# A change to a kernel

A Trainium2 kernel in Tile. Each change is traced through the code before it is run; then its result is given, and at the end why.

## The inputs

From the reference program:

~~~python
kernel_name = 'mk_rec_standalone_d1_rec_eca47e'
def setup_inputs(seed: int = 0):
    np.random.seed(seed)
    _w = jnp.asarray
    def _rec_inputs():
        import jax
        import jax.numpy as jnp
        _rk = jax.random.key(seed)
        r_x = -0.000520686 + 1.00062 * jax.random.normal(jax.random.fold_in(_rk, 1), (4096, 32, 16), jnp.float32)
        return r_x
    r_x = _rec_inputs()
    def _L0_rec_setup():
        import jax, jax.numpy as jnp
        import numpy as np
        EPS = 1e-05
        ROWS, FIELDS, EMB = (4096, 32, 16)
        def _batchnorm(h, gamma, beta):
            mean = jnp.mean(h, axis=(0, 2), keepdims=True)
            var = jnp.var(h, axis=(0, 2), keepdims=True)
            return (h - mean) * jax.lax.rsqrt(var + EPS) * gamma[None, :, None] + beta[None, :, None]
        def _cin_layer(out, x, W, b, gamma, beta):
            r, _, e = x.shape
            h = jnp.einsum('rne,rfe->rnfe', out, x).reshape(r, -1, e)
            h = jnp.einsum('rce,oc->roe', h, W) + b[None, :, None]
            return _batchnorm(h, gamma, beta)
        key = jax.random.key(seed)
        k = jax.random.split(key, 5)
        x = jax.random.normal(k[0], (ROWS, FIELDS, EMB), dtype=jnp.float32)
        W1 = jax.random.normal(k[1], (128, 1024), dtype=jnp.float32) * (1.0 / np.sqrt(1024))
        b1 = jax.random.normal(k[2], (128,), dtype=jnp.float32) * 0.01
        W2 = jax.random.normal(k[3], (128, 2048), dtype=jnp.float32) * (1.0 / np.sqrt(2048))
        b2 = jax.random.normal(k[4], (128,), dtype=jnp.float32) * 0.01
        g1 = jnp.ones((128,), jnp.float32)
        beta1 = jnp.zeros((128,), jnp.float32)
        g2 = jnp.ones((128,), jnp.float32)
        beta2 = jnp.zeros((128,), jnp.float32)
        return {'x': x, 'W1': W1, 'b1': b1, 'g1': g1, 'beta1': beta1, 'W2': W2, 'b2': b2, 'g2': g2, 'beta2': beta2}
    _L0_rec_all = _L0_rec_setup()
    _L0_rec_in = {k: v for k, v in _L0_rec_all.items() if k in ('W1', 'b1', 'g1', 'beta1', 'W2', 'b2', 'g2', 'beta2', )}
    del _L0_rec_all
    return {
        "r_x": r_x,
        "L0_rec_W1": _L0_rec_in["W1"],
        "L0_rec_b1": _L0_rec_in["b1"],
        "L0_rec_g1": _L0_rec_in["g1"],
        "L0_rec_beta1": _L0_rec_in["beta1"],
        "L0_rec_W2": _L0_rec_in["W2"],
        "L0_rec_b2": _L0_rec_in["b2"],
        "L0_rec_g2": _L0_rec_in["g2"],
        "L0_rec_beta2": _L0_rec_in["beta2"],
    }
~~~

## The kernel

This version passes the check below.

~~~python
from contextlib import ExitStack
import concourse.bass as bass
import concourse.tile as tile
from concourse import mybir
from concourse._compat import with_exitstack
FP = mybir.dt.float32
BF = mybir.dt.bfloat16
AF = mybir.ActivationFunctionType
ALU = mybir.AluOpType
AX = mybir.AxisListType
P = 128
ROWS, FIELDS, EMB = 4096, 32, 16
SITES = ROWS * EMB
T = 1024
NT = SITES // T
BLK = 512
KEEP = 64
EPS = 1e-5
OFF_A, OFF_B, OFF_D = (1, 1), (0, 5), (18, -3)
XROWS = 50
SB = 8
PARTS = [(0, 3), (48, 3), (96, 2)]
FIRST1, LAST1 = [512, 512], [512, 512]
FIRST2, LAST2 = [256, 256, 512], [512, 256, 256]
def fields(off):
    return [
        (off[0] + (2 * gh + gl) * off[1] + i) % FIELDS
        for gh in range(2) for i in range(FIELDS) for gl in range(2)
    ]
def pairs():
    a, b, d = (fields(o) for o in (OFF_A, OFF_B, OFF_D))
    c = b[64:] + b[:64]
    return [list(zip(*xy)) for xy in ((a, b), (a, d), (c, d), (b, d))]
SQUARES = next(m for m, c in enumerate(pairs()) if any(n == f for n, f in c))
def segments(first, last):
    found = []
    for t in range(NT):
        c = 0
        for w in first if t == 0 else last if t == NT - 1 else [T]:
            found.append((t, c, w))
            c += w
    return found
def blocks(w):
    return [slice(k, min(k + BLK, w)) for k in range(0, w, BLK)]
@with_exitstack
def tile_cin(ctx: ExitStack, tc: tile.TileContext, x, w1, w2, wl, bn, sel, out):
    nc = tc.nc
    const = ctx.enter_context(tc.tile_pool(name="const", bufs=1))
    dram = ctx.enter_context(tc.tile_pool(name="dram", bufs=1, space=bass.MemoryType.DRAM))
    psum = ctx.enter_context(tc.tile_pool(name="psum", bufs=4, space=bass.MemoryType.PSUM))
    xpool = ctx.enter_context(tc.tile_pool(name="xpool", bufs=4))
    rpool = ctx.enter_context(tc.tile_pool(name="rpool", bufs=9))
    ppool = ctx.enter_context(tc.tile_pool(name="ppool", bufs=2))
    qpool = ctx.enter_context(tc.tile_pool(name="qpool", bufs=4))
    zpool = ctx.enter_context(tc.tile_pool(name="zpool", bufs=5))
    ctx.enter_context(tc.manual_schedule())
    def ctile(name, shape, dtype=FP):
        return const.tile(shape, dtype, tag=name, name=name)
    def xat(t, row, col, dims):
        return bass.AP(x.tensor, x.offset + (t * XROWS + row) * T + col, dims)
    w1_sb = ctile("w1", [P, 4, P])
    w1m_sb = ctile("w1m", [P, 4, P])
    small = ctile("small", [P, 10 + SB])
    w2_sb = ctile("w2", [P, 16, P])
    sel_sb = ctile("sel", [KEEP, P + 8])
    wl1_sb = ctile("wl1", [P, P], BF)
    wl2_sb = ctile("wl2", [P, SB, P], BF)
    d1 = const.tile([P, ROWS // 2], FP, tag="d", name="d1")
    columns = [small[:, k : k + 1] for k in range(10 + SB)]
    (b1, g1, beta1, b2, g2, beta2, unequal), part, mine = columns[:7], columns[7:10], columns[10:]
    def pair_weights(m):
        if m == SQUARES:
            nc.vector.scalar_tensor_tensor(
                w1_sb[:, m, :], w1m_sb[:, m, :], unequal, w1_sb[:, m, :], ALU.mult, ALU.add
            )
        else:
            nc.vector.tensor_tensor(w1_sb[:, m, :], w1_sb[:, m, :], w1m_sb[:, m, :], ALU.add)
    def split(value, first, second, third, rest):
        nc.scalar.copy(first, value)
        nc.vector.tensor_tensor(rest, value, first, ALU.subtract)
        yield
        nc.scalar.copy(second, rest)
        nc.vector.tensor_tensor(third, rest, second, ALU.subtract)
        yield
    def leftover_weights():
        wl_sb = rpool.tile([P, T], FP, tag="r", name="wl")[:, : 4 * P].rearrange("p (a b c) -> p a b c", a=2, b=2)
        nc.gpsimd.dma_start(wl_sb, wl)
        yield
        w = rpool.tile([P, T], FP, tag="r", name="wlw")[:, : 2 * P].rearrange("p (a c) -> p a c", a=2)
        rest = rpool.tile([P, T], FP, tag="r", name="wlr")[:, : 2 * P].rearrange("p (a c) -> p a c", a=2)
        p = qpool.tile([P, T], BF, tag="q", name="wlp")[:, : 6 * P].rearrange("p (k a c) -> p k a c", k=3, a=2)
        nc.vector.tensor_tensor(w, wl_sb[:, :, 0, :], wl_sb[:, :, 1, :], ALU.add)
        yield from split(w, p[:, 0], p[:, 1], p[:, 2], rest)
        nc.vector.tensor_scalar(wl1_sb, p[:, 0, 0], part[0], None, ALU.mult)
        for k in (1, 2):
            nc.vector.scalar_tensor_tensor(wl1_sb, p[:, k, 0], part[k], wl1_sb, ALU.mult, ALU.add)
        for g in range(SB):
            nc.vector.tensor_scalar(wl2_sb[:, g, :], p[:, 2, 1], mine[g], None, ALU.mult)
        yield
    count = {}
    def statistics(ps, w, stats):
        for b in blocks(w):
            n = count.get(id(stats), 0)
            nc.vector.bn_stats(stats[:, n, :], ps[:, b])
            count[id(stats)] = n + 1
    def sums(d, row, h):
        w = h.shape[1]
        nc.vector.tensor_reduce(
            d[:, row : row + w // EMB], h.rearrange("p (r e) -> p r e", e=EMB), AX.X, ALU.add
        )
    def batchnorm(stats, bias, gamma, beta, l, between):
        mv, ve, sd, r, rg, c, mean = (
            ctile(f"{n}{l}", [P, 2 if n == "mv" else 1]) for n in ("mv", "ve", "sd", "r", "rg", "c", "mean")
        )
        ss = ctile(f"ss{l}", [P, 3])
        nc.vector.bn_aggr(mv, stats.rearrange("p a b -> p (a b)"))
        nc.vector.tensor_scalar(ve, mv[:, 1:2], EPS, None, ALU.add)
        nc.scalar.activation(sd, ve, AF.Sqrt)
        nc.vector.tensor_scalar(mean, mv[:, 0:1], bias, -1.0, ALU.add, ALU.mult)
        between()
        nc.vector.reciprocal(r, sd)
        nc.vector.tensor_scalar(c, r, r, ve, ALU.mult, ALU.mult)
        nc.vector.tensor_scalar(rg, r, gamma, None, ALU.mult)
        nc.vector.tensor_scalar(c, c, -0.5, 1.5, ALU.mult, ALU.add)
        nc.vector.tensor_tensor(ss[:, 0:1], rg, c, ALU.mult)
        nc.vector.scalar_tensor_tensor(ss[:, 1:2], mean, ss[:, 0:1], beta, ALU.mult, ALU.add)
        return ss
    h = [dram.tile([KEEP, T], FP, tag=f"h{t}", name=f"h{t}") for t in range(NT)]
    segs = segments(FIRST1, LAST1)
    N = len(segs)
    stats1 = const.tile([P, sum(len(blocks(w)) for *_, w in segs), 6], FP, tag="stats", name="stats1")
    xs, zs, pss, ls, ps3, qs, ds = {}, {}, {}, {}, {}, {}, {}
    def load1(s):
        t, c0, w = segs[s]
        xt = xs[s] = xpool.tile([P, 4, T], FP, tag="x", name="xt")
        for k, off in ((0, OFF_A), (2, OFF_B), (3, OFF_D)):
            for gh in range(2):
                nc.sync.dma_start(
                    xt[KEEP * gh : KEEP * (gh + 1), k, :w],
                    xat(t, off[0] + 2 * gh * off[1], c0, [[T, FIELDS], [off[1] * T, 2], [1, w]]),
                )
    def load_leftover(t, c0, w):
        ls[t, c0] = [rpool.tile([P, T], FP, tag="r", name="l") for _ in range(2)]
        for k, l in enumerate(ls[t, c0]):
            nc.sync.dma_start(l[:, :w], xat(t, 16 * k, c0, [[XROWS * T, SB], [T, 16], [1, w]]))
    def leftover(t, c0, w):
        if t not in ps3:
            ps3[t] = ppool.tile([P, 3, T], BF, tag="p3", name="p3")
        p3 = ps3[t][:, :, c0 : c0 + w]
        l, m = (one[:, :w] for one in ls.pop((t, c0)))
        nc.vector.tensor_tensor(l, l, m, ALU.mult)
        yield from split(l, p3[:, 0], p3[:, 1], p3[:, 2], m)
    def spread(s):
        t, c0, w = segs[s]
        q = qs[s] = qpool.tile([P, T], BF, tag="q", name="q")
        g = 16 * (t % SB)
        for k, (row, copies) in enumerate(PARTS):
            src = ps3[t - t % SB][g : g + 16, k, c0 : c0 + w]
            nc.sync.dma_start(
                q[row : row + 16 * copies, :w], src.unsqueeze(1).to_broadcast([16, copies, w])
            )
    def turn(s):
        xt, w = xs[s], segs[s][2]
        nc.scalar.copy(xt[:KEEP, 1, :w], xt[KEEP:, 2, :w])
        nc.scalar.copy(xt[KEEP:, 1, :w], xt[:KEEP, 2, :w])
    def products1(s):
        xt, w = xs.pop(s), segs[s][2]
        zs[s] = []
        for u, (one, two) in enumerate(((0, slice(2, 4)), (3, slice(1, 3)))):
            z = zpool.tile([P, 2, T], FP, tag="z", name="z")
            if s == 0:
                for k in range(2):
                    pair_weights(2 * u + k)
                    nc.vector.tensor_tensor(z[:, k, :w], xt[:, one, :w], xt[:, two, :w][:, k, :], ALU.mult)
            else:
                nc.vector.tensor_tensor(
                    z[:, :, :w], xt[:, one, :w].unsqueeze(1).to_broadcast([P, 2, w]), xt[:, two, :w], ALU.mult
                )
            zs[s] += [z[:, 0, :], z[:, 1, :]]
    def matmul1(s):
        ps = pss[s] = psum.tile([P, T], FP, tag="ps", name="ps")
        for b in blocks(segs[s][2]):
            for m, z in enumerate(zs[s]):
                nc.tensor.matmul(ps[:, b], w1_sb[:, m, :], z[:, b], start=(m == 0), stop=False)
        del zs[s]
    def matmul1_leftover(s):
        t, c0, w = segs[s]
        ps, q, p3 = pss[s], qs.pop(s), ps3[t - t % SB][:, 2, c0 : c0 + w]
        for b in blocks(w):
            nc.tensor.matmul(ps[:, b], wl1_sb, q[:, b], start=False, stop=False)
            nc.tensor.matmul(ps[:, b], wl2_sb[:, t % SB, :], p3[:, b], start=False, stop=True)
    def finish1(s):
        t, c0, w = segs[s]
        ps = pss.pop(s)
        statistics(ps, w, stats1)
        kt = rpool.tile([P, T], FP, tag="r", name="kt")
        nc.scalar.activation(kt[:KEEP, :w], ps[:KEEP, :w], AF.Identity, bias=b1[:KEEP])
        nc.gpsimd.dma_start(h[t][:, c0 : c0 + w], kt[:KEEP, :w])
        half, odd = t // 2, t % 2
        if not odd and c0 == 0:
            ds[half] = rpool.tile([P, T], FP, tag="r", name="dt")
        nc.scalar.activation(
            ds[half][KEEP * odd : KEEP * (odd + 1), c0 : c0 + w], ps[KEEP:, :w], AF.Identity, bias=b1[KEEP:]
        )
    def sums1(s):
        t, c0, w = segs[s]
        if t % 2 and c0 + w == T:
            sums(d1, t // 2 * (T // EMB), ds.pop(t // 2))
    segs2 = segments(FIRST2, LAST2)
    N2 = len(segs2)
    bs, rs = {}, {}
    def load2(s):
        t, c0, w = segs2[s]
        bs[s] = xpool.tile([P, 4, T], FP, tag="x", name="b")
        nc.sync.dma_start(bs[s][:, :, :w], xat(t, 0, c0, [[0, 16], [T, FIELDS], [1, w]]))
        for i in range(4):
            r = rs[s, i] = rpool.tile([P, T], FP, tag="r", name="r")
            src = h[t][16 * i : 16 * (i + 1), c0 : c0 + w]
            nc.sync.dma_start(r[:, :w], src.unsqueeze(1).to_broadcast([16, 8, w]))
    one = ctile("one", [P, 1])
    nc.vector.memset(one, 1.0)
    nc.scalar.activation(one, one, AF.Sqrt)
    nc.gpsimd.dma_start(w1_sb[:, 0, :], w1[0, :, 0, :])
    nc.gpsimd.dma_start(w1m_sb[:, 0, :], w1[1, :, 0, :])
    nc.gpsimd.dma_start(w1_sb[:, 1:, :], w1[0, :, 1:, :])
    nc.gpsimd.dma_start(w1m_sb[:, 1:, :], w1[1, :, 1:, :])
    nc.gpsimd.dma_start(small, bn)
    weights = leftover_weights()
    next(weights)
    lead = len(FIRST1)
    load1(0)
    load_leftover(*segs[0])
    load1(1)
    load_leftover(*segs[1])
    turn(0)
    products1(0)
    parts = [leftover(*segs[s]) for s in range(lead)]
    for _ in range(3):
        next(weights, None)
        next(parts[0], None)
    spread(0)
    turn(1)
    products1(1)
    list(parts[1])
    spread(1)
    load1(2)
    turn(2)
    parts = iter(())
    for s in range(N):
        t, c0, w = segs[s]
        if s + 3 < N:
            load1(s + 3)
        if t % SB == 2 and t + 6 < NT:
            load_leftover(t + 6, 0, T)
            parts = leftover(t + 6, 0, T)
        if s >= 1 and s + 2 < N:
            spread(s + 2)
        if s == 0:
            spread(2)
        if 12 <= t < 20:
            m = 2 * (t - 12)
            nc.sync.dma_start(w2_sb[:, m : m + 2, :], w2[:, m : m + 2, :])
        if t == 20:
            nc.sync.dma_start(sel_sb, sel)
        if s == N - 2:
            load2(0)
        if s >= 1 and s + 2 < N:
            turn(s + 2)
        if s >= 1 and s + 1 < N:
            products1(s + 1)
        if t % SB in (3, 4, 5):
            next(parts, None)
        matmul1(s)
        if s + 1 == lead:
            for k in range(lead):
                matmul1_leftover(k)
        elif s >= lead:
            matmul1_leftover(s)
        if s >= 1:
            finish1(s - 1)
            sums1(s - 1)
    finish1(N - 1)
    ss1 = batchnorm(stats1, b1, g1, beta1, 1, lambda: sums1(N - 1))
    ssm = ctile("ssm", [KEEP, 4, 2])
    nc.vector.tensor_tensor(
        ssm,
        ss1[:KEEP, 0:2].unsqueeze(1).to_broadcast([KEEP, 4, 2]),
        sel_sb[:, P:].rearrange("p (i k) -> p i k", k=2),
        ALU.mult,
    )
    ps_ss = psum.tile([P, T], FP, tag="ps", name="ps_ss")
    nc.tensor.matmul(ps_ss[:, :8], sel_sb[:, :P], ssm.rearrange("p i k -> p (i k)"), start=True, stop=True)
    ssa = ctile("ssa", [P, 4, 2])
    nc.vector.tensor_copy(ssa.rearrange("p i k -> p (i k)"), ps_ss[:, :8])
    def normalize(s, i):
        r, w = rs[s, i], segs2[s][2]
        nc.scalar.activation(r[:, :w], r[:, :w], AF.Identity, scale=ssa[:, i, 0:1], bias=ssa[:, i, 1:2])
    def unit2(s, i, g):
        w = segs2[s][2]
        ps, r, b = pss[s], rs[s, i], bs[s]
        z = zpool.tile([P, 2, T], FP, tag="z", name="z")
        nc.vector.tensor_tensor(
            z[:, :, :w], r[:, :w].unsqueeze(1).to_broadcast([P, 2, w]), b[:, 2 * g : 2 * g + 2, :w], ALU.mult
        )
        for j in range(2):
            m = 4 * i + 2 * g + j
            for k in blocks(w):
                nc.tensor.matmul(ps[:, k], w2_sb[:, m, :], z[:, j, k], start=(m == 0), stop=(m == 15))
    def sums2(s):
        t, c0, w = segs2[s]
        sums(d2, (t * T + c0) // EMB, pss.pop(s)[:, :w])
    for i in range(4):
        normalize(0, i)
    for s in range(N2):
        pss[s] = psum.tile([P, T], FP, tag="ps", name="ps")
        if s + 1 < N2:
            load2(s + 1)
        for i in range(4):
            for g in range(2):
                unit2(s, i, g)
            if s + 1 < N2:
                normalize(s + 1, i)
            if i == 1 and s >= 1:
                if s == 1:
                    d2 = const.tile([P, ROWS], FP, tag="d2", name="d2")
                    stats2 = const.tile(
                        [P, sum(len(blocks(w)) for *_, w in segs2), 6], FP, tag="stats", name="stats2"
                    )
                statistics(pss[s - 1], segs2[s - 1][2], stats2)
                sums2(s - 1)
            if s == 0 and i == 0:
                direct = ctile("direct", [P, 2])
                for odd in range(2):
                    to = slice(KEEP * odd, KEEP * (odd + 1))
                    nc.vector.tensor_copy(direct[to, 0:1], ss1[KEEP:, 0:1])
                    nc.vector.tensor_scalar(direct[to, 1:2], ss1[KEEP:, 1:2], float(EMB), None, ALU.mult)
                nc.gpsimd.tensor_scalar(d1, d1, direct[:, 0:1], direct[:, 1:2], ALU.mult, ALU.add)
                for odd in range(2):
                    nc.gpsimd.dma_start(
                        out[:KEEP].rearrange("p (t o r) -> p t o r", o=2, r=T // EMB)[:, :, odd, :],
                        d1[KEEP * odd : KEEP * (odd + 1)].rearrange("p (t r) -> p t r", r=T // EMB),
                    )
    statistics(pss[N2 - 1], segs2[-1][2], stats2)
    ss2 = batchnorm(stats2, b2, g2, beta2, 2, lambda: sums2(N2 - 1))
    bs2 = ctile("bs2", [P, 1])
    nc.vector.scalar_tensor_tensor(bs2, b2, ss2[:, 0:1], ss2[:, 1:2], ALU.mult, ALU.add)
    nc.vector.tensor_scalar(ss2[:, 2:3], bs2, float(EMB), None, ALU.mult)
    c = 0
    for q, n in enumerate((256, 768, 1024, 1024, 1024)):
        o = d2[:, c : c + n]
        nc.vector.tensor_scalar(o, o, ss2[:, 0:1], ss2[:, 2:3], ALU.mult, ALU.add)
        (nc.sync if q % 2 == 0 else nc.scalar).dma_start(out[KEEP:, c : c + n], o)
        c += n
def kernel(**inputs):
    import numpy as np
    import concourse.bacc as bacc
    from concourse.bass_utils import run_bass_kernel_spmd
    x = np.asarray(inputs["r_x"])
    w1 = np.asarray(inputs["L0_rec_W1"])
    w2 = np.asarray(inputs["L0_rec_W2"])
    xt = x.reshape(NT, T // EMB, FIELDS, EMB).transpose(0, 2, 1, 3).reshape(NT, FIELDS, T)
    xt = np.concatenate([xt, xt[:, : XROWS - FIELDS]], axis=1)
    w1nf = w1.reshape(P, FIELDS, FIELDS).transpose(1, 2, 0)
    idx = np.array(pairs()).transpose(2, 1, 0)
    w1t = np.stack([w1nf[idx[0], idx[1]], w1nf[idx[1], idx[0]]])
    p = np.arange(P)
    i1 = np.concatenate([np.repeat(np.arange(16), copies) for _, copies in PARTS])
    k1 = np.concatenate([np.tile(np.arange(copies), 16) for _, copies in PARTS])
    wlt = np.stack([np.stack([w1nf[i, i + 16], w1nf[i + 16, i]], axis=1) for i in (i1, p % 16)], axis=1)
    w2t = np.ascontiguousarray(w2.reshape(P, 4, 16, 8, 4).transpose(2, 3, 1, 4, 0)).reshape(P, 16, P)
    rows = np.zeros((P, 4 + SB), np.float32)
    rows[:, 0] = [n != f for n, f in pairs()[SQUARES]]
    rows[p, 1 + k1] = 1.0
    rows[p, 4 + p // 16] = 1.0
    bn = np.stack(
        [np.asarray(inputs[f"L0_rec_{k}"]) for k in ("b1", "g1", "beta1", "b2", "g2", "beta2")], axis=1
    )
    bn = np.concatenate([bn, rows], axis=1)
    n = np.arange(KEEP)
    sel = np.zeros((KEEP, P + 8), np.float32)
    sel[:, :P] = n[:, None] % 16 == p // 8
    sel[:, P:] = n[:, None] // 16 == np.arange(8) // 2
    nc = bacc.Bacc("TRN2", target_bir_lowering=False, num_devices=1)
    arrays, args = {}, []
    for name, a in (("x", xt), ("w1", w1t), ("w2", w2t), ("wl", wlt), ("bn", bn), ("sel", sel)):
        a = np.ascontiguousarray(a)
        arrays[f"in_{name}"] = a
        args.append(
            nc.dram_tensor(f"in_{name}", a.shape, mybir.dt.from_np(a.dtype), kind="ExternalInput").ap()
        )
    out = nc.dram_tensor("out", (KEEP + P, ROWS), FP, kind="ExternalOutput").ap()
    with tile.TileContext(nc) as tc:
        tile_cin(tc, *args, out)
    r = run_bass_kernel_spmd(nc, [arrays], core_ids=[0])
    return np.ascontiguousarray(r.results[0]["out"].T)
~~~

## The check

Each version is built for the chip and then run in the instruction-level simulator with its race detector on. The run must end, and the outputs must be finite and agree with the reference within bounds. A version can fail by a data race, a semaphore race, a deadlock, NaN or inf, wrong values, a read of memory that it has not written, or a refusal by the build. The simulator fills memory that was never written with NaN and refuses most reads of bytes that still belong to an earlier tile. Tile gives a tile its slot at its first write; tiles of one tag take their slots in the order in which the code first writes them, while other ready work may be reordered; a deadlock over slots is found when the kernel is built. The race detector takes semaphore waits and drains, with what follows from them, as order. Queue order serves between TensorE's matmuls and transposes, except in the row-tile case below; on another engine it does not order a compute instruction's write after an earlier compute instruction's read, whatever the distance. It also counts as data races, when nothing orders them, two engines on one PSUM bank and 32-partition quadrant, reads included; two matmuls from different row tiles of one tiling mode into one bank and quadrant; and two Pool instructions in which different Q7 cores both read or both write the same 16 partitions, the cores being counted from each operand's start partition. A wait on an engine's compute instruction covers its earlier compute instructions. Most reads of SBUF or PSUM bytes last written under another tensor's name are refused, padding included.

## Change 1, to the kernel above

~~~diff
--- before.py
+++ after.py
@@ -20,7 +20,8 @@
 XROWS = 50
 SB = 8
 PARTS = [(0, 3), (48, 3), (96, 2)]
-FIRST1, LAST1 = [512, 512], [512, 512]
+FIRST1, LAST1 = [512, 512], [512, 256, 256]
+START, MID = 11, (20, 6)
 FIRST2, LAST2 = [256, 256, 512], [512, 256, 256]
 def fields(off):
     return [
@@ -64,6 +65,7 @@
     w2_sb = ctile("w2", [P, 16, P])
     sel_sb = ctile("sel", [KEEP, P + 8])
     wl1_sb = ctile("wl1", [P, P], BF)
+    zeros = ctile("zeros", [P, BLK], BF)
     wl2_sb = ctile("wl2", [P, SB, P], BF)
     d1 = const.tile([P, ROWS // 2], FP, tag="d", name="d1")
     columns = [small[:, k : k + 1] for k in range(10 + SB)]
@@ -77,26 +79,32 @@
             nc.vector.tensor_tensor(w1_sb[:, m, :], w1_sb[:, m, :], w1m_sb[:, m, :], ALU.add)
     def split(value, first, second, third, rest):
         nc.scalar.copy(first, value)
+        yield
         nc.vector.tensor_tensor(rest, value, first, ALU.subtract)
+        nc.scalar.copy(second, rest)
         yield
-        nc.scalar.copy(second, rest)
         nc.vector.tensor_tensor(third, rest, second, ALU.subtract)
-        yield
     def leftover_weights():
         wl_sb = rpool.tile([P, T], FP, tag="r", name="wl")[:, : 4 * P].rearrange("p (a b c) -> p a b c", a=2, b=2)
         nc.gpsimd.dma_start(wl_sb, wl)
         yield
         w = rpool.tile([P, T], FP, tag="r", name="wlw")[:, : 2 * P].rearrange("p (a c) -> p a c", a=2)
         rest = rpool.tile([P, T], FP, tag="r", name="wlr")[:, : 2 * P].rearrange("p (a c) -> p a c", a=2)
-        p = qpool.tile([P, T], BF, tag="q", name="wlp")[:, : 6 * P].rearrange("p (k a c) -> p k a c", k=3, a=2)
+        p = ppool.tile([P, 3, T], BF, tag="p3", name="wlp")[:, :, : 2 * P].rearrange("p k (a c) -> p k a c", a=2)
         nc.vector.tensor_tensor(w, wl_sb[:, :, 0, :], wl_sb[:, :, 1, :], ALU.add)
         yield from split(w, p[:, 0], p[:, 1], p[:, 2], rest)
         nc.vector.tensor_scalar(wl1_sb, p[:, 0, 0], part[0], None, ALU.mult)
         for k in (1, 2):
             nc.vector.scalar_tensor_tensor(wl1_sb, p[:, k, 0], part[k], wl1_sb, ALU.mult, ALU.add)
         for g in range(SB):
+            if g == 2:
+                yield
             nc.vector.tensor_scalar(wl2_sb[:, g, :], p[:, 2, 1], mine[g], None, ALU.mult)
         yield
+    def keep_warm(n):
+        ps = psum.tile([P, T], FP, tag="ps", name="warm")
+        for _ in range(n):
+            nc.tensor.matmul(ps[:, :BLK], zeros[:, :P], zeros, start=True, stop=True)
     count = {}
     def statistics(ps, w, stats):
         for b in blocks(w):
@@ -108,7 +116,7 @@
         nc.vector.tensor_reduce(
             d[:, row : row + w // EMB], h.rearrange("p (r e) -> p r e", e=EMB), AX.X, ALU.add
         )
-    def batchnorm(stats, bias, gamma, beta, l, between):
+    def batchnorm(stats, bias, gamma, beta, l):
         mv, ve, sd, r, rg, c, mean = (
             ctile(f"{n}{l}", [P, 2 if n == "mv" else 1]) for n in ("mv", "ve", "sd", "r", "rg", "c", "mean")
         )
@@ -117,7 +125,6 @@
         nc.vector.tensor_scalar(ve, mv[:, 1:2], EPS, None, ALU.add)
         nc.scalar.activation(sd, ve, AF.Sqrt)
         nc.vector.tensor_scalar(mean, mv[:, 0:1], bias, -1.0, ALU.add, ALU.mult)
-        between()
         nc.vector.reciprocal(r, sd)
         nc.vector.tensor_scalar(c, r, r, ve, ALU.mult, ALU.mult)
         nc.vector.tensor_scalar(rg, r, gamma, None, ALU.mult)
@@ -133,7 +140,7 @@
     def load1(s):
         t, c0, w = segs[s]
         xt = xs[s] = xpool.tile([P, 4, T], FP, tag="x", name="xt")
-        for k, off in ((0, OFF_A), (2, OFF_B), (3, OFF_D)):
+        for k, off in ((2, OFF_B), (0, OFF_A), (3, OFF_D)):
             for gh in range(2):
                 nc.sync.dma_start(
                     xt[KEEP * gh : KEEP * (gh + 1), k, :w],
@@ -150,13 +157,13 @@
         l, m = (one[:, :w] for one in ls.pop((t, c0)))
         nc.vector.tensor_tensor(l, l, m, ALU.mult)
         yield from split(l, p3[:, 0], p3[:, 1], p3[:, 2], m)
-    def spread(s):
+    def spread(s, queue=nc.sync):
         t, c0, w = segs[s]
         q = qs[s] = qpool.tile([P, T], BF, tag="q", name="q")
         g = 16 * (t % SB)
         for k, (row, copies) in enumerate(PARTS):
             src = ps3[t - t % SB][g : g + 16, k, c0 : c0 + w]
-            nc.sync.dma_start(
+            queue.dma_start(
                 q[row : row + 16 * copies, :w], src.unsqueeze(1).to_broadcast([16, copies, w])
             )
     def turn(s):
@@ -219,6 +226,7 @@
             nc.sync.dma_start(r[:, :w], src.unsqueeze(1).to_broadcast([16, 8, w]))
     one = ctile("one", [P, 1])
     nc.vector.memset(one, 1.0)
+    nc.vector.memset(zeros, 0.0)
     nc.scalar.activation(one, one, AF.Sqrt)
     nc.gpsimd.dma_start(w1_sb[:, 0, :], w1[0, :, 0, :])
     nc.gpsimd.dma_start(w1m_sb[:, 0, :], w1[1, :, 0, :])
@@ -227,36 +235,53 @@
     nc.gpsimd.dma_start(small, bn)
     weights = leftover_weights()
     next(weights)
-    lead = len(FIRST1)
-    load1(0)
-    load_leftover(*segs[0])
-    load1(1)
-    load_leftover(*segs[1])
-    turn(0)
-    products1(0)
-    parts = [leftover(*segs[s]) for s in range(lead)]
-    for _ in range(3):
-        next(weights, None)
-        next(parts[0], None)
-    spread(0)
-    turn(1)
-    products1(1)
-    list(parts[1])
-    spread(1)
-    load1(2)
-    turn(2)
-    parts = iter(())
-    for s in range(N):
+    lead = len(FIRST1) + 2
+    parts = [leftover(*segs[s]) for s in range(len(FIRST1))]
+    for s in range(3):
+        load1(s)
+    for s in range(len(FIRST1)):
+        load_leftover(*segs[s])
+    load1(3)
+    keep_warm(START)
+    for s in range(lead):
+        turn(s)
+        products1(s)
+        matmul1(s)
+        if s < 2:
+            next(weights)
+            if s == 1:
+                next(weights)
+        if s >= 2:
+            next(parts[0], None)
+            next(parts[1], None)
+    for p in parts:
+        next(p, None)
+    for s in range(lead, lead + 2):
+        load1(s)
+    for s in range(lead):
+        spread(s, nc.gpsimd if s % 2 else nc.sync)
+    load1(lead + 2)
+    load_leftover(SB, 0, T)
+    spread(lead)
+    spread(lead + 1)
+    turn(lead)
+    products1(lead)
+    next(weights, None)
+    turn(lead + 1)
+    for s in range(lead):
+        matmul1_leftover(s)
+        finish1(s)
+        sums1(s)
+    parts = leftover(SB, 0, T)
+    for s in range(lead, N):
         t, c0, w = segs[s]
         if s + 3 < N:
             load1(s + 3)
-        if t % SB == 2 and t + 6 < NT:
-            load_leftover(t + 6, 0, T)
-            parts = leftover(t + 6, 0, T)
-        if s >= 1 and s + 2 < N:
+        if t % SB == 0 and t + SB < NT:
+            load_leftover(t + SB, 0, T)
+            parts = leftover(t + SB, 0, T)
+        if s + 2 < N:
             spread(s + 2)
-        if s == 0:
-            spread(2)
         if 12 <= t < 20:
             m = 2 * (t - 12)
             nc.sync.dma_start(w2_sb[:, m : m + 2, :], w2[:, m : m + 2, :])
@@ -264,23 +289,20 @@
             nc.sync.dma_start(sel_sb, sel)
         if s == N - 2:
             load2(0)
-        if s >= 1 and s + 2 < N:
+        if s + 2 < N:
             turn(s + 2)
-        if s >= 1 and s + 1 < N:
+        if s + 1 < N:
             products1(s + 1)
-        if t % SB in (3, 4, 5):
+        if t % 2 and t % SB < 7:
             next(parts, None)
         matmul1(s)
-        if s + 1 == lead:
-            for k in range(lead):
-                matmul1_leftover(k)
-        elif s >= lead:
-            matmul1_leftover(s)
-        if s >= 1:
+        matmul1_leftover(s)
+        if s > lead:
             finish1(s - 1)
             sums1(s - 1)
     finish1(N - 1)
-    ss1 = batchnorm(stats1, b1, g1, beta1, 1, lambda: sums1(N - 1))
+    keep_warm(MID[0])
+    ss1 = batchnorm(stats1, b1, g1, beta1, 1)
     ssm = ctile("ssm", [KEEP, 4, 2])
     nc.vector.tensor_tensor(
         ssm,
@@ -290,6 +312,7 @@
     )
     ps_ss = psum.tile([P, T], FP, tag="ps", name="ps_ss")
     nc.tensor.matmul(ps_ss[:, :8], sel_sb[:, :P], ssm.rearrange("p i k -> p (i k)"), start=True, stop=True)
+    keep_warm(MID[1])
     ssa = ctile("ssa", [P, 4, 2])
     nc.vector.tensor_copy(ssa.rearrange("p i k -> p (i k)"), ps_ss[:, :8])
     def normalize(s, i):
@@ -329,6 +352,7 @@
                 statistics(pss[s - 1], segs2[s - 1][2], stats2)
                 sums2(s - 1)
             if s == 0 and i == 0:
+                sums1(N - 1)
                 direct = ctile("direct", [P, 2])
                 for odd in range(2):
                     to = slice(KEEP * odd, KEEP * (odd + 1))
@@ -341,7 +365,8 @@
                         d1[KEEP * odd : KEEP * (odd + 1)].rearrange("p (t r) -> p t r", r=T // EMB),
                     )
     statistics(pss[N2 - 1], segs2[-1][2], stats2)
-    ss2 = batchnorm(stats2, b2, g2, beta2, 2, lambda: sums2(N2 - 1))
+    ss2 = batchnorm(stats2, b2, g2, beta2, 2)
+    sums2(N2 - 1)
     bs2 = ctile("bs2", [P, 1])
     nc.vector.scalar_tensor_tensor(bs2, b2, ss2[:, 0:1], ss2[:, 1:2], ALU.mult, ALU.add)
     nc.vector.tensor_scalar(ss2[:, 2:3], bs2, float(EMB), None, ALU.mult)
~~~

### Trace

1. Diff, in order.
   - `LAST1` becomes three pieces; `START`, `MID` are added.
   - `zeros`, bf16 [128, 512], is added to `const`.
   - `split` has its two yields moved.
   - `wlp` moves from tag `q` to tag `p3`; `leftover_weights` gains a yield at `g == 2`.
   - `keep_warm` writes a `ps` tile by matmul.
   - `batchnorm` loses `between`; `sums1(N - 1)` and `sums2(N2 - 1)` move later.
   - `load1` changes its DMA order; `spread` takes a queue.
   - A memset of `zeros` is added.
   - The prologue now covers `lead` = 4 segments, and the loop starts at s = 4.
   - The loop changes when leftovers are loaded (`t % SB == 0`) and advanced (`t % 2 and t % SB < 7`).
   - Two `keep_warm` calls stand around the layer-1 normalisation.

2. `LAST1`. Segments are s=0 (0,0,512), s=1 (0,512,512), s=2 t=1, s=3 t=2, s=4 t=3, and generally s=t+1 up to t=62; then t=63 gives s=64, 65, 66, so N=67. `stats1` has 2+124+3=129 rows of 24 bytes, and `statistics` fills 129. `sums1(66)` sees `c0 + w` = 768+256 = 1024, so the last pair of t is summed once. Consistent.

3. Space. Pools: x 65536, r 36864, p3 12288, q 8192, z 40960, in all 163840. Const: w1 and w1m 4096, small 96, w2 8192, sel 544, wl1 256, zeros 1024, wl2 2048, d 8192, stats 3136 (130 rows for layer 2), d2 16384, small columns about 800, in all about 44768. The total is about 208608 bytes against about 208 KiB. It fits by about 4.3 KB.

4. `keep_warm`. `zeros` is written by the Vector memset before the first matmul, under its own name. The output is 512 fp32, one bank; operands are bf16 in SBUF. Nobody reads the tile, and the next tenant of the slot is written by TensorE or waits for release. With four `ps` slots, warm takes one, segments 0 to 2 the others, and segment 3 takes warm's after its matmuls. At the middle, all earlier `ps` tiles end in `finish1(N - 1)`. Closed.

5. Does the weight generator finish? Next 1 issues the DMA. At s=0 next 2 writes `w`, `p[:,0]`. At s=1 next 3 writes `rest`, `p[:,1]`, and next 4 writes `p[:,2]`, `wl1_sb` and `wl2_sb` g=0,1. The later `next(weights, None)` writes g=2..7, before `matmul1_leftover(0)`. All complete.

6. Does each first leftover finish? `split` now has two yields, so `leftover` needs three advances: product and first part; rest and second part; third part. `parts[0]` and `parts[1]` are advanced at s=2, at s=3, and in `for p in parts: next(p, None)`. Three each, so `ps3[0]` is whole before `spread(0)`.

7. Can tag `q` lock? `spread(0..3)` fill four slots, and `spread(4)` is written before `matmul1_leftover(0)` in the text. The sync DMA of q4 waits for q0's reader. That reader on TensorE needs q0, `wl1_sb`, `wl2_sb` and `ps3[0]`. Vector's last writes of `wl2_sb`, g=2..7, stand behind `products1(4)`, whose `load1(4)` stands earlier on sync. None of them needs q4, and `load1(6)` and `load_leftover(8)` stand before `spread(4)`. No cycle.

8. Other tags. x: 0..3, then 4, 5, 6 take slots freed by `products1(0..2)`; segment 7 takes that of 3. r: wl, four l, w, rest make 7, the two for t=8 make 9, and `kt` follows after earlier readers. z: two for segment 4 and two for segment 5 make 4 of 5. At the end, the last `dt` plus `load2(0)` and `load2(1)` make 9, and `sums1(N - 1)` needs none of the later ones. Closed.

9. Is the leftover of group 8 complete? `parts = leftover(SB, 0, T)` is created unstarted. The loop advances under `if t % 2 and t % SB < 7:`. By hand: s=4, t=3, advance 1: tile, product, first part. t=4 none. s=6, t=5, advance 2: `rest` and `second`. t=6 none. t=7: 7 % 8 = 7, not below 7, none. s=9, t=8: `load_leftover(16, 0, T)` and `parts = leftover(16, 0, T)` replace the generator. Advance 3, with `nc.vector.tensor_tensor(third, rest, second, ALU.subtract)`, never runs for group 8.

10. Do later groups match? Group 16 is created at t=8 and advanced at 9, 11, 13: three. A middle one, group 40, is created at t=32 and advanced at 33, 35, 37: three. The last, group 56, is created at t=48 and advanced at 49, 51, 53. Only group 8 loses its t=1 advance, because t=1 and t=2 now lie in the prologue.

11. Who reads the missing plane? At s=7 (t=6), `spread(9)` has t=8, g=0, and for k=2 reads `ps3[8][0:16, 2, 0:1024]` by DMA. Later `matmul1_leftover(9)` reads `ps3[8][:, 2, ...]` on all partitions as `p3`. No other line writes plane 2 of that tile.

12. What lies there? Tag `p3` has two slots: `wlp` is written first, `ps3[0]` second, and `ps3[8]` third, in the slot of `wlp`, since `ps3[0]` is still read up to t=7. Plane 2 columns 0..255 hold bytes written as `wlp`; columns 256..1023 were never written. The read therefore meets another tile's bytes and unwritten memory in one DMA.

13. Remaining places. `spread` on gpsimd is a plain bf16 copy, legal there. `sums2(N2 - 1)` still reads its PSUM tile before d2 is scaled. `direct` reads `ss1`, and `sums1(N - 1)` is called before the gpsimd use of `d1`. These hold.

14. Forecast: the fault is fixed by counting and independent of schedule. The first consequence is the read in `spread(9)` of bytes never written under `ps3[8]`'s name; NaN would only follow if that read were let through.

Verdict before the run: it reads memory that it has not written, or goes out of bounds (chance of passing: 3 in 100).

### Result

The version read memory that it had not written, or went out of bounds.

~~~text
RuntimeError: Attempt to read data for sbuf tensor p3_412 (id: 61) accessed memory that's potentially conflicting with
  - wlp_232 (line 93, id: 30)
~~~

## Trying a fix

Steps 9 to 12 found this fault: `p3_412` is `ps3[8]`, whose plane 2 was never written, and `wlp_232` is the earlier tenant of its slot. Group 8 needs one more advance, before `spread(9)`; at t=7 it would come after that spread.

~~~diff
--- before.py
+++ after.py
@@ -274,4 +274,5 @@
         sums1(s)
     parts = leftover(SB, 0, T)
+    next(parts)
     for s in range(lead, N):
         t, c0, w = segs[s]
~~~

Group 8 now advances once before the loop and again at t=3 and t=5, so plane 2 is written before `spread(9)` at t=6. Its first write waits for the last reads of `wlp`, already issued, and for two loads that stand before `spread(4)` on the sync queue. No tile or byte is added, and later groups keep three advances. What remains is a slot fault from the patch itself, or a race or value fault that the first stop hid. Chance of passing: 89 in 100.

The patched version passed the check.

The run confirms the count: with one `next(parts)` before the loop, group 8 has its third plane before `spread(9)`. The patch cures the fault and keeps the whole change. It puts group 8's first product and copy ahead of `turn(6)` and `products1(5)` in the text, and its second advance at t=3, ahead of `matmul1(4)`. The two lines could also stand between `next(weights, None)` and `turn(lead + 1)`, which no run tested. The patched version was not run on a chip.

## Why change 1 failed

The rule comes from the check: most reads of bytes last written under another tensor's name are refused, and the read in `spread(9)` is one of them. The missing write comes from the code. Before the change every group after the first had its three advances at `t % SB` of 3, 4 and 5, all inside the loop and after its own `load_leftover`; group 0 was advanced in the prologue. On a chip nothing would fill the plane, so t = 8 to 15 would use old weight parts and whatever else the slot held (not run).

The trace in hindsight. The forecast before the run was right. Step 9 decided it by running the loop condition from t = 3, and steps 11 and 12 carried it to the reader and the slot. The patched version adds one advance and leaves space and, within each tag, the order of tile requests as they were, so its passing also bears out steps 3, 7 and 8. Which instruction met the refusal first remains likely rather than shown.

To carry over. When a loop that advances a generator starts at a later trip or changes its condition, count the `next` calls for the first group separately, up to its first reader. The count must be at least one more than the yields before the last write that a reader needs: here two yields, so three calls.
